# A change to a kernel

A Trainium2 kernel in Tile. Each change is traced through the code before it is run; then its result is given, and at the end why.

## The inputs

From the reference program:

~~~python
kernel_name = 'mk_adaln_d1_jaxref_r8_9aa6c8'
~~~

The reference program's inputs, by name, type and shape:

~~~text
L0_attn_u: float32 [4, 512, 256]
L0_attn_W_in: float32 [4640, 256]
L0_attn_conv_w: float32 [4352, 1, 4]
L0_attn_conv_b: float32 [4352]
L0_attn_z_bias: float32 [256]
L0_attn_D: float32 [32]
L0_attn_W_out: float32 [256, 256]
L0_ffn_W1: float32 [1024, 256]
L0_ffn_W2: float32 [256, 1024]
L0_ffn_W3: float32 [1024, 256]
L0_c: float32 [4, 256]
L0_wmod: float32 [256, 1536]
~~~

## The kernel

This version passes the check below. Parts that the changes do not touch are left out, as marked.

~~~python
from contextlib import ExitStack
from heapq import heappop, heappush
from itertools import count
import re
import ml_dtypes
import numpy as np
import concourse.bacc as bacc
import concourse.bass as bass
import concourse.tile as tile
from concourse import mybir
from concourse.bass_utils import run_bass_kernel_spmd
F32 = mybir.dt.float32
F32R = mybir.dt.float32r
BF16 = mybir.dt.bfloat16
AF = mybir.ActivationFunctionType
ALU = mybir.AluOpType
PSUM = bass.MemoryType.PSUM
DRAM = bass.MemoryType.DRAM
NB, S, DM = 4, 512, 256
NH, HD = 32, 8
Q = 64
NC = S // Q
# ... lines 23 to 29 stand in the diff
    def __getitem__(self, key):
        key = key if isinstance(key, tuple) else (key,)
        shape, dims, at = [], self.dims, self.at
        new, lo, first = [], 0, at[:2] if at else None
        for d, n in enumerate(self.shape):
            k = key[d] if d < len(key) else slice(None)
            if isinstance(k, slice):
                r = range(*k.indices(n))
                start, step, size = r.start, r.step, len(r)
                shape.append(size)
            else:
                start, step, size = k, 1, None
            if dims:
                if d == 0:
                    first = (at[0] + start, at[0] + start + (size or 1))
                    if size is not None:
                        new.append(0)
                else:
                    lo += start * dims[d]
                    if size is not None:
                        new.append(dims[d] * step)
        if dims:
            base = at[2] + lo
            top = base + 1 + sum((n - 1) * w for n, w in zip(shape, new) if w)
            at = (*first, base, top)
            dims = new if new and new[0] == 0 else None
        return View(self.tile, self.chain + (("__getitem__", (key,)),), dims, at, shape)
    def _step(self, name, args, shape, **kw):
        return View(self.tile, self.chain + ((name, args, kw),), None, self.at, shape)
    def rearrange(self, pattern, **kw):
        old, new = [[g.strip("()").split() for g in re.findall(r"\([^)]*\)|\S+", side)] for side in pattern.split("->")]
        size = dict(kw)
        for names, n in zip(old, self.shape):
            for name in names:
                if name not in size and all(o in size for o in names if o != name):
                    size[name] = n // int(np.prod([size[o] for o in names if o != name]))
        return self._step("rearrange", (pattern,), [int(np.prod([size[o] for o in names])) for names in new], **kw)
    def unsqueeze(self, d):
        return self._step("unsqueeze", (d,), [*self.shape[:d], 1, *self.shape[d:]])
    def to_broadcast(self, shape):
        return self._step("to_broadcast", (shape,), list(shape))
    def bitcast(self, dtype):
        return View(self.tile, self.chain + (("bitcast", (dtype,), {}),), self.dims, self.at, self.shape)
    def apply(self, fn, shape):
        return View(self.tile, self.chain + ((None, (fn,), {}),), None, self.at, shape)
    def count(self):
        return int(np.prod(self.shape[1:]))
    def real(self):
        r = self.tile.get()
        for name, args, *kw in self.chain:
            if name is None:
                r = args[0](r)
            elif name == "__getitem__":
                r = r[args[0]]
            else:
# ... lines 85 to 93 stand in the diff
        return self.made
    def view(self):
        dims = [0] + [int(np.prod(self.shape[d + 1 :])) for d in range(1, len(self.shape))]
        return View(self, (), dims, (0, self.shape[0], 0, int(np.prod(self.shape[1:]))), self.shape)
class Op:
    def __init__(self, engine, when, seq):
        self.engine, self.when, self.seq = engine, when, seq
        self.calls, self.hold, self.lag, self.form, self.tables = [], 0.0, 0.0, None, None
        self.deps, self.waits, self.followers = {}, 0, []
        self.start = self.ready = None
        self.filler, self.bytes = False, 0
class Engine:
    def __init__(self, plan, name, real):
# ... lines 107 to 128 stand in the diff
        stack = ExitStack()
        self.merge = True
        stack.callback(self.apart)
        return stack
    def apart(self):
        self.merge, self.open = False, None
    merge = False
    def add(self, engine, method, args, kw):
        out, rest = args[0], [a for a in (*args[1:], *kw.values()) if isinstance(a, View)]
        kind = kw.pop("kind", None)
        op = self.open
        same = op is not None and op.engine is engine and engine.name == "PE" and (
            self.merge or op is self.ops[-1] and op.root is out.tile)
        if not same:
            op = Op(engine, self.now, len(self.ops))
            op.root = out.tile if isinstance(out, View) else None
            self.ops.append(op)
            self.open = op
        offset = op.hold
        for v in rest:
            self.touch(op, v, False, offset)
        if isinstance(out, View):
            self.touch(op, out, True, offset)
        op.calls.append((method, args, kw))
        self.price(op, engine.name, method, args, kw, kind)
        return op
    def price(self, op, e, method, args, kw, kind):
        if e == "PE":
            ns, op.form = KINDS[kind]
            op.hold += ns
# ... lines 159 to 167 stand in the diff
        scalars = sum(v.count() == 1 for v in [*ins[1:], *kw.values()] if isinstance(v, View))
        if e == "ACT":
            if method == "dma_start":
                op.hold, op.lag = 560, 2500
                return
            op.hold = 50 + 0.8333 * n + (0 if ins and ins[0].tile.psum else 43) + 92 * scalars
            op.lag = 118
            f = args[2]
            op.tables = {AF.Ln: 1, AF.Exp: 0, AF.Tanh: 0}.get(f)
        elif e == "DVE":
            op.hold = 64 + 1.042 * n + 61 * scalars
            if method == "tensor_tensor_scan":
                op.hold += 1.03 * n
            elif method in ("tensor_copy", "memset"):
                op.hold = 64 + 0.53 * n if method == "tensor_copy" and n < 1500 else 64 + 0.28 * n
            op.lag = 85
        else:
            op.hold = (1050 if n == S - 3 else 60 + 2.32 * n if method == "tensor_tensor" else 60 + 1.0 * n)
            if method == "tensor_tensor" and ALU.pow in args:
                op.hold = 1000
# ... lines 188 to 200 stand in the diff
            if prior is op or not (write or wrote or t.psum and prior.engine is not op.engine):
                continue
            if at and view.at and (at[1] <= view.at[0] or view.at[1] <= at[0] or at[3] <= view.at[2] or view.at[3] <= at[2]):
                if not (t.psum and prior.engine is not op.engine):
                    continue
            if prior.engine is op.engine and not wrote:
                self.depend(op, prior, None)
            else:
                self.depend(op, prior, offset)
        t.uses.append((op, view.at, write))
    def depend(self, op, prior, offset):
        old = op.deps.get(prior, -1)
# ... lines 213 to 218 stand in the diff
                d.followers.append(o)
        names = ("PE", "ACT", "DVE", "POOL", "SP")
        free, avail = dict.fromkeys(names, 0.0), {n: [] for n in names}
        form, table, line, ring = 0, 0, 0.0, []
        fillers = [o for o in self.ops if o.filler]
        todo = sorted((o for o in self.ops if not o.filler), key=lambda o: (o.when, o.seq))
        head = 0
        for o in todo:
            if not o.waits:
                o.ready = 0.0
                avail[o.engine.name].append(o)
        order, left = [], len(todo)
        while left:
            while todo[head].start is not None:
                head += 1
            limit = todo[head].when + self.window
            best = None
            for n in names:
                c = [o for o in avail[n] if o.when <= limit]
                if c:
                    at = max(free[n], min(o.ready for o in c))
                    if best is None or at < best[0]:
                        best = at, n, c
            at, n, c = best
            if n == "SP" and len(ring) >= 8:
                at = max(at, ring[-8])
            c = [o for o in c if o.ready <= at + self.slack.get(n, 0.0)]
            if n == "PE":
                if fillers and at - free[n] > 300 and fillers[0].root.after.first.start is None:
                    o = fillers.pop(0)
                    o.start = max(free[n], 2000.0)
# ... lines 250 to 263 stand in the diff
                table = o.tables
            o.start = at
            avail[n].remove(o)
            free[n] = at + o.hold
            end = at + o.hold + o.lag
            if n == "SP":
# ... lines 270 to 277 stand in the diff
            left -= 1
            for f in o.followers:
                off = f.deps[o]
                if off is None:
                    r = o.start
                else:
                    r = o.end - off + (60 if f.engine is not o.engine else 35)
                    if f.engine.name == "POOL" and n != "POOL":
                        r += 90
                    if f.engine is o.engine and n in ("PE", "SP"):
                        r = o.start if n == "PE" else o.end
                f.ready = r if f.ready is None else max(f.ready, r)
                f.waits -= 1
                if not f.waits and not f.filler:
                    avail[f.engine.name].append(f)
        self.order = sorted(order, key=lambda o: o.start)
        return max(o.end for o in todo)
    def issue(self):
        real = lambda a: a.real() if isinstance(a, View) else a
        for o in self.order:
            for method, args, kw in o.calls:
                getattr(o.engine.real, method)(*map(real, args), **{k: real(v) for k, v in kw.items()})
def mamba_ffn(tc, ctx, u, c_t, wmod, win_t, cw, cb, zb, dsk, wo_t, w13_t, w2_t,
              k_ident, k_reset, k_dl, k_dr, k_had, k_own, out):
    nc = tc.nc
    plan = Plan(slack=SLACK, retile=RETILE, window=WINDOW)
    ve, ac, gp, pe, sp = [Engine(plan, n, e) for n, e in (("DVE", nc.vector), ("ACT", nc.scalar), ("POOL", nc.gpsimd),
                                                          ("PE", nc.tensor), ("SP", nc.sync))]
    E = ctx.enter_context
    NL = 6
    plan.now = -20.0
    et = mybir.EngineType
    E(tc.manual_schedule(engines={et.SP, et.PE, et.DVE, et.Activation, et.Pool}))
    const_pool = E(tc.tile_pool(name="const", bufs=1))
    wk = E(tc.tile_pool(name="wk", bufs=2))
    dram_pool = E(tc.tile_pool(name="dram", bufs=1, space=DRAM))
    ps_p = E(tc.tile_pool(name="ps_p", bufs=3, space=PSUM))
    ps_m = E(tc.tile_pool(name="ps_m", bufs=3, space=PSUM))
    ps_1 = E(tc.tile_pool(name="ps_1", bufs=1, space=PSUM))
    class Fixed:
        def __init__(self, pool):
# ... lines 319 to 333 stand in the diff
        return t
    def work(shape, name, tag, bufs=2, dtype=F32):
        return plan.tile(lambda: wk.tile(shape, dtype, name=name, tag=tag, bufs=bufs), shape, tag, bufs)
    def mtile(shape, name):
        return bank(ps_m, shape, name, "m", 3)
    def ptile(name):
        return bank(ps_p, [128, S], name, "p", 3)
    def load_x(which, b, src, step=4):
        t = work([128, 4, DM], f"x{which}{b}", "x", 1)
        for n in range(0, 4, step):
            sp.dma_start(t[:, n : n + step], src[:, n : n + step])
# ... lines 345 to 347 left out
    x_in = {0: load_x(0, 0, tok_rows(u[0]), 2)}
# ... lines 349 to 355 left out
    for _ in range(FILLERS):
        plan.open = None
        pe.matmul(zeros, idle[:, :128], idle, start=True, stop=True, kind="b512").filler = True
    plan.open = None
    c_sb = cload(c_t.rearrange("(k p) b -> p k b", p=128), [128, 2, NB], "c_sb")
    msc = const.tile([128, 8, NB], F32, name="msc")
    gdr = dram.tile([NB, 2, DM], F32, name="gdr")
    th = const.tile([128, 2, NB], F32, name="th")
    ac.activation(th, c_sb, AF.Tanh, scale=0.5)
    sc = const.tile([128, 2, NB], F32, name="sc")
# ... lines 366 to 368 left out
    def load_mod(grp, eng, *tag):
        t = wms[grp] = work([128, 2, DM], f"wm{grp}", *tag)
        eng.dma_start(t, wmod[:, DM * grp : DM * grp + DM].rearrange("(k p) c -> p k c", p=128))
        return t
    wms = {}
    for grp in (0, 1):
        load_mod(grp, sp, "bt", 6)
    ident = cload(k_ident, [128, 128], "ident", sp)
    def modulation(which):
        pm = mtile([128, 4, NB], f"pm{which}")
        for w in range(2):
            wm = wms[3 * which + w]
            for k in range(2):
                for kk in range(2):
                    pe.matmul(pm[:, 2 * w + k], wm[:, kk, 128 * k : 128 * k + 128], sc[:, kk],
                              start=(kk == 0), stop=(kk == 1), kind="tiny")
        ve.tensor_copy(msc[:, 4 * which : 4 * which + 2], pm[:, 0:2])
        ve.tensor_scalar(msc[:, 4 * which + 2 : 4 * which + 4], pm[:, 2:4], 1.0, None, ALU.add)
    def gates():
        pg = mtile([128, 512], "pg")
        for n, grp in enumerate((2, 5)):
            wm = wms[grp]
# ... lines 391 to 398 stand in the diff
        ve.scalar_tensor_tensor(gr, sg, -1.0, gr, ALU.add, ALU.mult)
        after(2, sp.dma_start, gdr, gr.rearrange("b (n d) -> b n d", n=2))
    modulation(0)
    def load_gate(which, b):
        t = work([128, DM], f"gate{which}{b}", "gate")
        sp.dma_start(t, gdr.apply(lambda r: bass.AP(r.tensor, r.offset + (2 * b + which) * DM, [[0, 128], [1, DM]]), [128, DM]))
        return t
    wds = const.tile([128, NB, 4, 2, NH], F32, name="wds")
    hzb = const.tile([128, 2], F32, name="hzb")
    xpad = const.tile([128, 2, NC, 4, 32], F32, name="xpad")
    sts = [const.tile([128, NC - 1, 4, 32], F32, name=f"sts{pp}") for pp in range(2)]
# ... lines 410 to 412 left out
    dls = [const.tile([94, 8, 128], BF16, name=f"dl{n}") for n in range(2)]
    drs = [const.tile([94, 4, S], BF16, name=f"dr{n}") for n in range(2)]
    kdl = const.tile([94, 128], BF16, name="kdl")
    kdr = const.tile([94, S], BF16, name="kdr")
    def spread_constants(n):
        ve.tensor_copy(dls[n], kdl.unsqueeze(1).to_broadcast([94, 8, 128]))
        ve.tensor_copy(drs[n][:88], kdr[:88].unsqueeze(1).to_broadcast([88, 4, S]))
    def fetch(src, c0, width, name, tag="stage", bufs=3):
        ts = []
        for k in range(2):
            t = work([128, width], f"{name}{k}_{c0}", tag, bufs)
            sp.dma_start(t, src[128 * k : 128 * k + 128, c0 : c0 + width])
            ts.append(t)
        return ts
    def split(dst, ts, e=ac):
        for k, t in enumerate(ts):
            d = dst[:, :, k]
            if e is ac:
# ... lines 431 to 436 left out
    wo = const.tile([128, 2, 2, DM], F32R, name="wo")
    wq = {}
    def fetch_quad(n, half, **kw):
        return fetch(win_t[:, 544 + 1024 * n : 544 + 1024 * n + 1024], 512 * half, 512, f"wq{n}", **kw)
    def split_quad(n, half, ts, e=ac):
        wq[n, half] = work([128, 2, 2, 512], f"wq{n}{half}", "wq", 4, F32R)
        split(wq[n, half], ts, e)
    def load_quad(n, half):
        split_quad(n, half, fetch_quad(n, half))
# ... lines 446 to 450 left out
    def load_wo():
        for k in range(2):
            st = work([128, 512], f"wo{k}", "stage", 3)
            sp.dma_start(st[:, :DM], wo_t[128 * k : 128 * k + 128])
            ve.tensor_scalar(st[:, :DM], st[:, :DM], 0.5, None, ALU.mult)
            ve.tensor_copy(wo[:, 0, k], st[:, :DM])
            gp.tensor_tensor(wo[:, 1, k], st[:, :DM], wo[:, 0, k].bitcast(F32), ALU.subtract)
    w2d = dram.tile([128, 8, 2, DM], F32, name="w2d")
    w2s = {}
    def prepare_w2(cc):
        src, dst = [work([128, 8, 64], f"w2{v}{cc}", "stage", 3) for v in "ab"]
        sp.dma_start(src, w2_t[cc])
        for h in (1, 2, 4):
            v = "p (x two h) d -> p two x h d"
            s_, d_ = src.rearrange(v, two=2, h=h), dst.rearrange(v, two=2, h=h)
            ve.tensor_tensor(d_[:, 0], s_[:, 0], s_[:, 1], ALU.add)
            gp.tensor_tensor(d_[:, 1], s_[:, 0], s_[:, 1], ALU.subtract)
            src, dst = dst, src
        w2s[cc] = src
    def finish_w2(cc):
        src = w2s.pop(cc)
        ph = mtile([128, 8, 64], f"hd{cc}")
        pe.matmul(ph, had, src, start=True, stop=True, kind="had")
# ... lines 474 to 502 left out
    def modulate(b, which, xn):
# ... lines 504 to 506 left out
        for k in range(2):
            for t in range(4):
                pe.transpose(pts[k][:, 128 * t : 128 * t + 128], xn[:, t, 128 * k : 128 * k + 128], ident, kind="turn")
        full = [work([128, S], f"hf{which}{b}{k}", "hf") for k in range(2)]
# ... lines 511 to 519 left out
    def spill(name, tiles):
        d = dram.tile([128, 2, 2, S], F32, name=name)
        for k in range(2):
            after(2, sp.dma_start, d[:, k], tiles[k].bitcast(F32))
        return d
    def refill(name, d):
        ts = []
        for k in range(2):
            t = work([128, 2, S], f"{name}{k}", "ht", 6, F32R)
            sp.dma_start(t.bitcast(F32), d[:, k])
            ts.append(t)
        return ts
    ht, htd, h2d, x2d, ygd = {}, {}, {}, {}, {}
    wdec, p_dr, p_dr3, p_end = {}, {}, {}, {}
    xns, fulls, phss, dfs = {}, {}, {}, {}
    def prologue(b, part, fill=None):
        if part == 0:
            if b not in x_in:
                x_in[b] = load_x(0, b, tok_rows(u[b]))
            xns[b] = normalize(b, 0, x_in.pop(b))
        elif part == 1:
            fulls[b], ht[0, b] = modulate(b, 0, xns.pop(b))
            htd[b] = spill(f"htd{b}", ht[0, b])
        elif part == 2:
            full = fulls.pop(b)
            acc = mtile([128, 3, 128], f"pa{b}")
            pa, sums, rest = acc[:, 0], acc[:, 1], acc[:, 2]
            for k in range(2):
                for t in range(4):
                    pe.matmul(pa[32 * t : 32 * t + 32], wa[:, k], full[k][:, 128 * t : 128 * t + 128],
                              start=(k == 0), stop=(k == 1), skip_group_check=True, tile_position=(0, 32 * t), kind="sums")
# ... lines 551 to 555 left out
                fill()
            ve.scalar_tensor_tensor(pa, pa, 0.0, e, ALU.max, ALU.add)
            ve.tensor_tensor_scan(sums, reset, pa, 0.0, ALU.mult, ALU.subtract)
            parts = work([128, 3, 128], f"parts{b}", "parts", 1, BF16)
            ve.tensor_copy(parts[:, 0], sums)
            ve.tensor_tensor(rest, sums, parts[:, 0], ALU.subtract)
            ve.tensor_copy(parts[:, 1], rest)
            ve.tensor_tensor(parts[:, 2], rest, parts[:, 1], ALU.subtract)
            phs = phss[b] = work([128, 128], f"phs{b}", "phs", 1)
            ac.activation(phs, sums, AF.Copy)
# ... lines 566 to 572 stand in the diff
            df = dfs[b] = work([128, 128], f"df{b}", "df", 1)
            p_c = phs.rearrange("p (c l) -> p c l", l=Q)
            ve.tensor_tensor(df.rearrange("p (c l) -> p c l", l=Q), p_c[:, :, Q - 1 :].to_broadcast([128, 2, Q]),
                             p_c, ALU.subtract)
            ac.activation(df, df, AF.Exp)
        else:
            pw = mtile([128, 128], f"pw{b}")
            pe.transpose(pw, dfs.pop(b), ident, kind="turn")
            wdec[b] = wds[:, b]
            for q in range(2):
# ... lines 583 to 591 stand in the diff
        v = work([128, S], "cv", "cv", 3)
        ac.activation(v, ps, AF.Copy, scale=w[:, 0:1])
        ve.scalar_tensor_tensor(dst[:, 1:], ps[:, : S - 1], w[:, 2:3], dst[:, 1:], ALU.mult, ALU.add)
        ve.scalar_tensor_tensor(dst[:, 2:], ps[:, : S - 2], w[:, 1:2], dst[:, 2:], ALU.mult, ALU.add)
        gp.tensor_tensor(dst[:, 3:], dst[:, 3:], v[:, : S - 3], ALU.add)
    units = [(i, b) for i in range(2) for b in range(NB)]
# ... lines 598 to 610 stand in the diff
        return i, b, (k // 4) % 2, k % 4
    lts, bcs, ccs, bts, exs, des, xcs, xds, dcs, stt, pys, zts = ({} for _ in range(12))
    def load_d(m):
        n, pp = divmod(m, 2)
        i, b = units[n]
# ... lines 616 to 624 stand in the diff
        pe.matmul(pl, dls[k // 8 % 2][:, 2 * g + pp], drs[pp][:, g], start=True, stop=True, kind="b512")
        lts[k] = work([128, S], f"l{k}", "l", NL)
        ac.activation(lts[k], pl, AF.Exp)
    def project(k, half):
        i, b, pp, g = where(k)
        w = wq[2 * i + pp, g // 2]
        tl = 2 + 8 * (2 * i + pp) + 2 * g
        dct, nm, nb = ((bcs, "bc", 3), (ccs, "cc", 8))[half]
        pb = ptile(f"p{nm}{k}")
        proj(pb, w, 256 * (g % 2) + 128 * half, ht[i, b])
        dct[k] = work([128, S], f"{nm}{k}", nm, nb)
        conv(pb, tl + half, dct[k])
    def attend(k):
        ks = (k - 1, k)
        pgs = [mtile([128, S], f"pG{n}") for n in ks]
        with plan.together():
            for c in range(NC):
                for n, pg in list(zip(ks, pgs))[::-1]:
                    for j in range(2):
                        i, o = 64 * j, 64 * (j ^ (n % 2))
                        r, l = slice(i, i + 64), slice(Q * c, Q * c + Q)
                        pe.matmul(pg[o : o + 64, l], bcs[n][r, l], ccs[n][r, l], start=True, stop=True,
                                  tile_position=(i, o), kind="quad")
        for n, pg in zip(ks, pgs):
            ve.tensor_tensor(lts[n], pg, lts[n], ALU.mult)
    def turn_b(k):
        bc = bcs[k]
        pt = mtile([128, 4, 128], f"bT{k}")
        for t in range(4):
            pe.transpose(pt[:, t], bc[:, 128 * t : 128 * t + 128], ident, kind="turn")
        bts[k] = work([128, 4, 128], f"bt{k}", "bt", 6)
        ac.activation(bts[k], pt, AF.Copy)
# ... lines 657 to 666 stand in the diff
        ex = exs[n]
        ac.activation(ex, ex, AF.Exp)
        de = work([128, 16, NC], f"dx{n}", "dx", 1)
        ac.activation(de.rearrange("p (a g j) c -> p a g (j c)", a=2, g=4),
                      des.pop(n).rearrange("p (g a j) c -> p a g (j c)", a=2, g=4), AF.Exp)
        ac.activation(de[:, :, 0:1], de[:, :, 0:1], AF.Copy, scale=0.0)
        dc = dcs[n] = work([128, 16, HD, NC], f"dc{n}", "dc", 1)
        ac.activation(dc, de.unsqueeze(2).to_broadcast([128, 16, HD, NC]), AF.Copy)
    def x_proj(n):
        i, b = units[n]
# ... lines 677 to 680 left out
    def x_part2(n):
        xds[n] = []
        for hf in range(2):
            xd = work([128, 4, 2, Q], f"xd{n}{hf}", "xd", 2)
            xch = xcs[n][:, 256 * hf : 256 * hf + 256].rearrange("p (c l) -> p c l", l=Q)
            ac.activation(xd, xch.unsqueeze(2).to_broadcast([128, 4, 2, Q]), AF.Copy)
            xds[n].append(xd)
    def x_part3(n):
        i, b = units[n]
        for hf, xd in enumerate(xds.pop(n)):
            pt = mtile([128, 4, 128], f"xt{n}{hf}")
            for c in range(4):
                pe.transpose(pt[:, c], xd[:, c].rearrange("p r l -> p (r l)"), ident, kind="turn")
            v = xpad[:, :, 4 * hf : 4 * hf + 4, :, :16].rearrange("p a c g x -> p a (c g) x")
            v = v.apply(lambda r: bass.AP(r.tensor, r.offset, [r.ap[0], [r.ap[1][0] + 16, 2], *r.ap[2:]]), [128, 2, 16, 16])
            ve.tensor_tensor(v, pt.rearrange("p c (g a x) -> p a (c g) x", g=4, a=2),
                             own[:, 0].unsqueeze(1).unsqueeze(1).to_broadcast([128, 2, 16, 16]), ALU.mult)
            for t in range(2):
                ve.tensor_tensor(xwz[:, 2 * hf + t].rearrange("p h q x -> p q h x"),
                                 pt[:, 2 * t : 2 * t + 2].rearrange("p q (h x) -> p q h x", x=8),
                                 wdec[b][:, 2 * hf + t, :, 16 * i : 16 * i + 16]
                                 .unsqueeze(3).to_broadcast([128, 2, 16, 8]), ALU.mult)
    def states(m):
        pp = m % 2
        pst = mtile([128, 4, 128], f"ps{m}")
        for t in range(4):
            for g in range(4):
                pe.matmul(pst[32 * g : 32 * g + 32, t], xwz[:, t, 4 * g + 2 * pp : 4 * g + 2 * pp + 2].rearrange("p h q x -> p (h q x)"),
                          bts[4 * m + g][:, t], start=True, stop=True, tile_position=(0, 32 * g), kind="sums")
# ... lines 710 to 713 left out
    def intra(m):
        n, pp = divmod(m, 2)
        if pp == 0:
            pys[n] = bank(ps_1, [128, S], f"py{n}", "y"), bank(ps_1, [128, S], f"pi{n}", "yi")
        py = pys[n][0]
        for c in range(NC):
            for g in range(4):
                l = slice(Q * c, Q * c + Q)
                pe.matmul(py[32 * g : 32 * g + 32, l], xpad[:, pp, c, g], lts[4 * m + g][:, l],
                          start=(pp == 0 and c == 0), stop=(pp == 1), skip_group_check=True,
                          tile_position=(0, 32 * g), kind="outs")
        for g in range(4):
            lts.pop(4 * m + g)
    def turn_states(m):
        n, pp = divmod(m, 2)
        st = stt.pop(m)
        pt = mtile([128, 4, 16, NC], f"sT{m}")
        for t in range(4):
            pe.transpose(pt[:, :, :, 2 * t : 2 * t + 2].rearrange("p g (h x) q -> p (g h) q x", h=2), st[:, t], ident, kind="turn")
        sn = work([128, 4, 16, NC], f"sn{m}", "xd", 2)
        ve.tensor_tensor_scan(sn.rearrange("p g x c -> p (g x c)"),
                              dcs[n][:, 8 * pp : 8 * pp + 8].rearrange("p h x c -> p (h x c)"),
# ... lines 736 to 739 left out
    def inter(m):
        n, pp = divmod(m, 2)
# ... lines 742 to 747 left out
                          tile_position=(0, 32 * g), kind="outs")
        for g in range(4):
            ccs.pop(4 * m + g)
    def gate_z(n):
# ... lines 752 to 763 left out
        py, pi = pys.pop(n)
# ... lines 765 to 786 left out
    def finish_unit(n, part):
# ... lines 788 to 804 left out
        elif i == 1 and part == 3:
            _, h2 = modulate(b, 1, xns.pop(b))
            h2d[b] = spill(f"h2d{b}", h2)
    wf = {}
    def load_ffn(h, *c0s):
# ... lines 810 to 821 left out
    sp.dma_start(kdr, k_dr)
    q10 = fetch_quad(1, 0, **early)
    zb_sb = cload(zb, [128, 2], "zb_sb", sp)
    d_sb = cload(dsk, [128, 2], "d_sb", sp)
    own = cload(k_own, [128, 4, 16], "own", sp)
    q11 = fetch_quad(1, 1)
    had = cload(k_had, [128, 128], "had", sp)
    prologue(0, 0)
    split_quad(0, 0, q00)
    prologue(0, 1)
    x_in[1] = load_x(0, 1, tok_rows(u[1]))
    prologue(0, 2)
# ... lines 834 to 837 left out
    load_d(0)
    for k in range(AHEAD):
        for half in range(2):
            project(k, half)
        if k == 1:
            split_quad(1, 0, q10)
    x_proj(0)
    split_quad(1, 1, q11)
    prologue(0, 3)
    for k in range(LOOK_P):
        prep_l(k)
    h2 = {}
    w2h = []
    def ffn_up(b, f):
# ... lines 852 to 859 left out
        hi = work([128, S], f"fh{b}{f}", "cc", 8, F32R)
        lo = work([128, S], f"fl{b}{f}", "cc", 8, F32R)
        ac.activation(hi, t, AF.Copy)
        (ve if (b, f) == (NB - 1, 7) else gp).tensor_tensor(lo, t, hi.bitcast(F32), ALU.subtract)
        return hi, lo
    def ffn_down(b, f, hid, pds):
        for t in range(4):
            tok = slice(128 * t, 128 * t + 128)
            for m, (a, w_) in enumerate(PASSES):
                pe.matmul(pds[t // 2][:, t % 2], hid[a][:, tok], w2h[f][:, w_],
                          start=(f == 0 and t % 2 == 0 and m == 0), stop=(f == 7 and m == 2),
                          skip_group_check=True, kind="f256")
    def ffn_out(b, pds, gb, x2):
        w = 1 if b == NB - 1 else 2
        for t in range(0, 4, w):
            e = ve if b == NB - 1 and t >= 2 else gp
            o = work([128, 2, DM], f"fo{b}{t}", "ot", 2)
            pd = pds[t // 2][:, t % 2 : t % 2 + w]
            ve.tensor_tensor(o[:, :w], pd, gb.unsqueeze(1).to_broadcast([128, w, DM]), ALU.mult)
            e.tensor_tensor(x2[:, t : t + w], x2[:, t : t + w], o[:, :w], ALU.add)
            sp.dma_start(tok_rows(out[b])[:, t : t + w], x2[:, t : t + w])
    hid, pds, x2, gb = {}, {}, {}, {}
    def up(s_):
        hid[s_] = ffn_up(s_ // 8, s_ % 8)
    def down(s_):
        b, f = divmod(s_, 8)
        if f == 0:
            pds[b] = [bank(ps_1, [128, 2, DM], f"pd{v}{b}", v) for v in ("y", "yi")]
        ffn_down(b, f, hid.pop(s_), pds[b])
    def load_out(b):
        x2[b], gb[b] = load_x(2, b, x2d[b]), load_gate(1, b)
    def out_ffn(b):
# ... lines 892 to 898 stand in the diff
        h2[b] = refill(f"h2{b}", h2d[b])
    def next_ht(b):
        ht[1, b] = refill(f"hr{b}", htd[b])
    def next_mods(*grps):
        for grp in grps:
            load_mod(grp, sp, "stage", 3)
    def preload(b):
        x_in[b] = load_x(0, b, tok_rows(u[b]))
# ... lines 907 to 972 stand in the diff
def _constants():
    p = np.arange(128)
    reset = np.tile((p % Q != 0).astype(np.float32), (128, 1))
    l, c = np.arange(S) % Q, np.arange(S) // Q
    dl = np.zeros((94, 128), BF)
    dl[:64] = np.arange(64)[:, None] == (p % Q)[None, :]
    dr = np.zeros((94, S), BF)
    dr[:64] = np.where(l[None, :] < np.arange(64)[:, None], -1e30, 0.0)
    for part in range(3):
        dr[64 + 8 * part : 72 + 8 * part] = -1.0 * (np.arange(NC)[:, None] == c[None, :])
        for j in range(2):
            dl[88 + 3 * j + part] = p // Q == j
    had = np.array([[1.0]])
    while had.shape[0] < 128:
        had = np.block([[had, had], [had, -had]])
    own = (p // 64)[:, None, None] ^ (np.arange(4) % 2)[None, :, None] == (np.arange(16) // 8)[None, None, :]
    return dict(k_own=own.astype(np.float32), k_ident=np.eye(128, dtype=np.float32), k_reset=reset, k_dl=dl, k_dr=dr,
                k_had=(had / 64.0).astype(np.float32))
def kernel(L0_attn_u, L0_attn_W_in, L0_attn_conv_w, L0_attn_conv_b, L0_attn_z_bias, L0_attn_D, L0_attn_W_out,
# ... lines 992 to 995 left out
    for i in range(2):
        for pp in range(2):
            for g in range(4):
                for base in (256, 2304):
                    h = 16 * i + 4 * g + 2 * pp
                    n = np.arange(128)
                    order.append(base + 64 * h + (n ^ 64 if g % 2 else n))
# ... lines 1003 to 1008 left out
    arrays = dict(
# ... lines 1010 to 1018 left out
        w13_t=A(np.stack([np.asarray(w).reshape(8, 128, DM) for w in (L0_ffn_W1, L0_ffn_W3)], 1).reshape(2 * HF, DM).T),
# ... lines 1020 to 1023 left out
    aps = {n: nc.dram_tensor(n, v.shape, BF16 if v.dtype == BF else F32, kind="ExternalInput").ap() for n, v in arrays.items()}
    out = nc.dram_tensor("out_y", (NB, S, DM), F32, kind="ExternalOutput").ap()
# ... lines 1026 to 1031 left out
~~~

## The check

Each version is built for the chip and then run in the instruction-level simulator with its race detector on. The run must end, and the outputs must be finite and agree with the reference within bounds. A version can fail by a data race, a semaphore race, a deadlock, NaN or inf, wrong values, a read of memory that it has not written, or a refusal by the build. The simulator fills memory that was never written with NaN and refuses most reads of bytes that still belong to an earlier tile. Tile gives a tile its slot at its first write; tiles of one tag take their slots in the order in which the code first writes them, while other ready work may be reordered; a deadlock over slots is found when the kernel is built. The race detector takes semaphore waits and drains, with what follows from them, as order. Queue order serves between TensorE's matmuls and transposes, except in the row-tile case below; on another engine it does not order a compute instruction's write after an earlier compute instruction's read, whatever the distance. It also counts as data races, when nothing orders them, two engines on one PSUM bank and 32-partition quadrant, reads included; two matmuls from different row tiles of one tiling mode into one bank and quadrant; and two Pool instructions in which different Q7 cores both read or both write the same 16 partitions, the cores being counted from each operand's start partition. A wait on an engine's compute instruction covers its earlier compute instructions. Most reads of SBUF or PSUM bytes last written under another tensor's name are refused, padding included.

## Change 1, to the kernel above

~~~diff
--- before.py
+++ after.py
@@ -23,7 +23,7 @@
 HF = 1024
 EPS = 1e-5
 BF = ml_dtypes.bfloat16
-SLACK, RETILE, WINDOW, FILLERS = dict(PE=100.0), 0.5, 6.0, 60
+SLACK, RETILE, WINDOW, FILLERS = dict(PE=60.0), 0.6, 10.0, 60
 class View:
     def __init__(self, tile, chain=(), dims=None, at=None, shape=None):
         self.tile, self.chain, self.dims, self.at, self.shape = tile, chain, dims, at, shape
@@ -85,9 +85,9 @@
                 r = getattr(r, name)(*args, **kw[0])
         return r
 class Tile:
-    def __init__(self, make, shape, psum=False):
-        self.make, self.shape, self.psum = make, list(shape), psum
-        self.made, self.uses, self.behind, self.first, self.next = None, [], None, None, None
+    def __init__(self, make, shape, psum=False, outside=False):
+        self.make, self.shape, self.psum, self.outside = make, list(shape), psum, outside
+        self.made, self.uses, self.first = None, [], None
     def get(self):
         if self.made is None:
             self.made = self.make()
@@ -107,22 +107,21 @@
         self.plan, self.name, self.real = plan, name, real
     def __getattr__(self, method):
         return lambda *args, **kw: self.plan.add(self, method, args, kw)
-KINDS = dict(f512=(229, 0), f256=(119, 0), turn=(109, 0), b512=(216, 0), quad=(30, 1), outs=(33, 2), sums=(54, 2),
+KINDS = dict(f512=(229, 0), f256=(119, 0), turn=(109, 3), b512=(216, 0), quad=(31.3, 1), outs=(29.3, 2), sums=(56, 2),
              tiny=(224, 0), had=(960, 0), gate=(432, 0))
+def retiling(a, b):
+    if a == b or {a, b} == {0, 3}:
+        return 0
+    return (100 if a in (1, 2) else 80) if b in (1, 2) else 140 if b == 3 else 215
 class Plan:
     def __init__(self, slack, retile, window):
         self.ops, self.now, self.open, self.tags = [], 0.0, None, {}
         self.slack, self.retile, self.window = slack, retile, window
-    def tile(self, make, shape, tag=None, bufs=1, psum=False):
-        t = Tile(make, shape, psum)
+    def tile(self, make, shape, tag=None, bufs=1, psum=False, outside=False):
+        t = Tile(make, shape, psum, outside)
         if tag:
-            ring = self.tags.setdefault(tag, [])
-            if len(ring) >= bufs:
-                t.behind = ring[-bufs]
-            if ring:
-                t.next = ring[-1]
-                ring[-1].after = t
-            ring.append(t)
+            t.due, t.bufs = self.now, bufs
+            self.tags.setdefault(tag, []).append(t)
         return t.view()
     def together(self):
         self.open = None
@@ -159,9 +158,13 @@
             op.lag = 165
             return
         if e == "SP":
-            n = args[0].count() * args[0].shape[0] if isinstance(args[0], View) else args[1].count() * args[1].shape[0]
-            op.bytes = 4 * n
-            op.hold, op.lag = 560, 0
+            store = not isinstance(args[0], View) or args[0].tile.outside
+            v = args[1] if store else args[0]
+            op.bytes = 4 * v.count() * v.shape[0] / (110 if store else 280)
+            if kind:
+                op.bytes = min(op.bytes, 400)
+            op.delay = kind or (2000 if store else 1700)
+            op.hold, op.lag = 500, 0
             return
         n = args[0].count()
         ins = [a for a in args[1:] if isinstance(a, View)]
@@ -188,13 +191,9 @@
             op.lag = 45
     def touch(self, op, view, write, offset):
         t = view.tile
+        assert write or t.outside or any(w for *_, w in t.uses), "nothing has been written to this tile"
         if t.first is None:
             t.first = op
-            for prior in ([] if t.behind is None else {id(o): o for o, *_ in t.behind.uses}.values()):
-                if not prior.filler:
-                    self.depend(op, prior, 0.0)
-            if t.next is not None and t.next.first not in (None, op) and not t.next.first.filler:
-                self.depend(op, t.next.first, None)
         if t.first is not op and not op.filler and not t.first.filler:
             self.depend(op, t.first, None)
         for prior, at, wrote in t.uses:
@@ -213,6 +212,16 @@
         if old == -1 or old is None or offset is not None and offset < old:
             op.deps[prior] = offset
     def schedule(self):
+        for ring in self.tags.values():
+            ring.sort(key=lambda t: t.due)
+            for n, t in enumerate(ring):
+                prior = {o: 0.0 for o, *_ in ring[n - t.bufs].uses} if n >= t.bufs else {}
+                if n:
+                    ring[n - 1].after = t
+                    prior.setdefault(ring[n - 1].first, None)
+                for o, offset in prior.items():
+                    if o is not t.first and not o.filler and not t.first.filler:
+                        self.depend(t.first, o, offset)
         for o in self.ops:
             o.waits = len(o.deps)
             for d in o.deps:
@@ -250,14 +259,14 @@
                     free[n] = o.start + o.hold
                     order.append(o)
                     continue
-                o = min(c, key=lambda o: (o.when + self.retile * (o.form != form) + 4e-3 * max(0.0, o.ready - at) / 10, o.seq))
+                o = min(c, key=lambda o: (o.when + self.retile * (retiling(form, o.form) > 0) + 4e-3 * max(0.0, o.ready - at) / 10, o.seq))
             elif n == "ACT":
                 o = min(c, key=lambda o: (o.when + 1.0 * (o.tables not in (None, table)), o.seq))
             else:
                 o = min(c, key=lambda o: (o.when, o.seq))
             at = max(free[n], o.ready)
             if n == "PE":
-                at += 92 * (o.form != form)
+                at += retiling(form, o.form)
                 form = o.form
             if n == "ACT" and o.tables not in (None, table):
                 at += 1290
@@ -270,8 +279,8 @@
                 if len(ring) >= 8:
                     o.start = at = max(at, ring[-8])
                     free[n] = at + o.hold
-                line = max(line, at + 1000) + o.bytes / 190
-                end = line + 1200
+                line = max(line, at) + o.bytes
+                end = line + o.delay
                 ring.append(end)
             o.end = end
             order.append(o)
@@ -319,15 +328,17 @@
             self.pool = pool
         def tile(self, shape, dtype, name):
             t = self.pool.tile(shape, dtype, name=name)
-            return plan.tile(lambda: t, shape)
+            return plan.tile(lambda: t, shape, outside=self.pool is dram_pool)
     const, dram = Fixed(const_pool), Fixed(dram_pool)
     def bank(pool, shape, name, tag, bufs=1):
         return plan.tile(lambda: pool.tile(shape, F32, name=name, tag=tag), shape, tag, bufs, True)
     agenda, now, ids = [], [0], count()
-    def at_time(t, fn, *args):
-        heappush(agenda, (t, next(ids), fn, args))
+    def at_time(t, due, fn, *args):
+        heappush(agenda, (t, next(ids), due, fn, args))
     def after(dt, fn, *args):
-        at_time(now[0] + dt, fn, *args)
+        at_time(now[0] + dt, plan.now + dt, fn, *args)
+    def at(t, kind, fn, *args):
+        at_time(t + R[kind], t + T[kind], fn, *args)
     def cload(src, shape, name, eng=ac):
         t = const.tile(shape, F32, name=name)
         eng.dma_start(t, src)
@@ -391,8 +402,8 @@
             for kk in range(2):
                 pe.matmul(pg[:NB, 256 * n : 256 * n + 256], sc[:, kk], wm[:, kk],
                           start=(kk == 0), stop=(kk == 1), kind="gate")
-        gr = work([NB, 512], "gr", "l", NL)
-        sg = work([NB, 512], "sg", "l", NL)
+        sg = work([NB, 512], "sg", "hf")
+        gr = work([NB, 512], "gr", "hf")
         ve.tensor_scalar(sg, pg[:NB], 0.0, 2.0, ALU.is_ge, ALU.mult)
         ac.activation(gr, pg[:NB], AF.Abs)
         ve.tensor_scalar(gr, gr, 0.25, None, ALU.max)
@@ -566,7 +577,7 @@
             p_dr3[b] = dram.tile([NH, 3, S], BF16, name=f"p3{b}")
             p_dr[b] = dram.tile([NH, S], F32, name=f"pd{b}")
             p_end[b] = dram.tile([NH, NC], F32, name=f"pend{b}")
-            sp.dma_start(p_dr3[b].rearrange("h r (t l) -> t h r l", t=4), parts)
+            sp.dma_start(p_dr3[b].rearrange("h r (t l) -> t h r l", t=4), parts, kind=3000)
             after(1, write_sums, b, phs)
         elif part == 3:
             phs = phss.pop(b)
@@ -583,9 +594,9 @@
                 ac.activation(wdec[b][:, :, q], pw.rearrange("p (t h) -> p t h", h=NH), AF.Copy,
                               scale=own[:, 0, 8 * q : 8 * q + 1])
     def write_sums(b, phs):
-        sp.dma_start(p_dr[b].rearrange("h (t l) -> t h l", t=4), phs)
+        sp.dma_start(p_dr[b].rearrange("h (t l) -> t h l", t=4), phs, kind=4300)
         for t in range(4):
-            sp.dma_start(p_end[b][:, 2 * t : 2 * t + 2], phs[32 * t : 32 * t + 32, Q - 1 :: Q])
+            sp.dma_start(p_end[b][:, 2 * t : 2 * t + 2], phs[32 * t : 32 * t + 32, Q - 1 :: Q], kind=5800)
     def conv(ps, tl, dst):
         w = cw_sb[:, tl]
         ac.activation(dst, ps, AF.Identity, bias=cb_sb[:, tl : tl + 1], scale=w[:, 3:4])
@@ -598,13 +609,23 @@
     NP = 64
     LOOK_P = 1
     AHEAD = 2
+    R = dict(
+        attend=0.12, turn_b=0.13, prep_l=-1.31, proj_b=-1.11, proj_c=-1, load_d=-3.13,
+        states=-0.03, intra=0.1, turn=1.47, inter=2.53,
+        x_proj=1.32, x0=-1.5, x1=2.12, x2=3.46, x3=3.77, gate_z=5.89, fin0=3.54, fin1=3.96, fin2=4.99, fin3=6.63,
+        pro0=-11.83, pro1=-7.06, pro2=-4.93, pro3=-4.48, pro4=-3.88, next_ht=-3.77, pro04=0.27,
+        quads=1.55, xz1=32.3, wo=19.68, mod=18.99, w2=40.89, wf0=56.74, wf1=62.02, wf2=62.29,
+        load_w2=63.01, first_h2=59.14, lag=4.89, next_h2=-2.27, load_x=-10.97,
+        spread=0.3, up=0.8, load_out=8.94, out=11.89,
+    )
     T = dict(
         attend=0.12, turn_b=0.13, prep_l=-1.31, proj_b=-1.11, proj_c=-1, load_d=-3.13,
         states=-0.03, intra=0.1, turn=1.47, inter=2.53,
         x_proj=1.32, x0=-1.5, x1=2.12, x2=3.46, x3=3.77, gate_z=5.89, fin0=3.54, fin1=3.96, fin2=4.99, fin3=6.63,
         pro0=-11.83, pro1=-7.06, pro2=-4.93, pro3=-4.48, pro4=-3.88, next_ht=-3.77, pro04=0.27,
         quads=1.55, xz1=32.3, wo=19.68, mod=18.99, w2=40.89, wf0=56.74, wf1=62.02, wf2=62.29,
-        load_w2=63.01, w2tag=0, w2gp=0, first_h2=59.14, lag=4.89, next_h2=-2.27,
+        load_w2=63.01, first_h2=59.14, lag=4.89, next_h2=-2.27, load_x=-10.97,
+        spread=0.3, up=0.8, load_out=8.94, out=11.89,
     )
     def where(k):
         i, b = units[k // 8]
@@ -616,9 +637,9 @@
         t = p_dr3[b]
         if pp == 0:
             src = t.apply(lambda r: bass.AP(r.tensor, r.offset + 16 * i * 3 * S, [[Q, 3 * NC], [3 * S, 16], [1, Q]]), [24, 16, Q])
-            sp.dma_start(dls[n % 2][64:88], src)
+            sp.dma_start(dls[n % 2][64:88], src, kind=2200)
         src = t.apply(lambda r: bass.AP(r.tensor, r.offset + (16 * i + 2 * pp) * 3 * S, [[S, 6], [12 * S, 4], [1, S]]), [6, 4, S])
-        sp.dma_start(drs[pp][88:94], src)
+        sp.dma_start(drs[pp][88:94], src, kind=2200)
     def prep_l(k):
         i, b, pp, g = where(k)
         pl = mtile([128, S], f"pl{k}")
@@ -657,10 +678,10 @@
     def x_fetch(n):
         i, b = units[n]
         exs[n] = work([128, S], f"ex{n}", "ex")
-        sp.dma_start(exs[n], p_dr[b].apply(lambda r: bass.AP(r.tensor, r.offset + 16 * i * S, [[S, 16], [0, 8], [1, S]]), [128, S]))
+        sp.dma_start(exs[n], p_dr[b].apply(lambda r: bass.AP(r.tensor, r.offset + 16 * i * S, [[S, 16], [0, 8], [1, S]]), [128, S]), kind=3600)
         des[n] = work([128, 16, NC], f"de{n}", "de", 1)
         sp.dma_start(des[n], p_end[b].apply(lambda r: bass.AP(r.tensor, r.offset + 16 * i * NC,
-                                                              [[0, 128], [NC, 16], [1, NC]]), [128, 16, NC]))
+                                                              [[0, 128], [NC, 16], [1, NC]]), [128, 16, NC]), kind=3800)
     def x_part1(n):
         x_decays(n)
     def x_decays(n):
@@ -892,7 +913,7 @@
         ffn_out(b, pds.pop(b), gb.pop(b), x2.pop(b))
     def load_w2():
         for f in range(8):
-            t = work([128, 2, DM], f"w2h{f}", *(("w2h", 8) if T["w2tag"] else ("l", NL) if f < NL else ("bc", 3)), F32R)
+            t = work([128, 2, DM], f"w2h{f}", *(("l", NL) if f < NL else ("bc", 3)), F32R)
             sp.dma_start(t.bitcast(F32), w2d[:, f])
             w2h.append(t)
     def next_h2(b):
@@ -907,66 +928,66 @@
     def xz1():
         split_xz(1, fetch_xz(1))
     for m in range(16):
-        at_time(4 * m + 4 + T["states"], states, m)
-        at_time(4 * m + 4 + T["intra"], intra, m)
-        at_time(4 * m + 4 + T["turn"], turn_states, m)
-        at_time(4 * m + 4 + T["inter"], inter, m)
+        at(4 * m + 4, "states", states, m)
+        at(4 * m + 4, "intra", intra, m)
+        at(4 * m + 4, "turn", turn_states, m)
+        at(4 * m + 4, "inter", inter, m)
         if m:
-            at_time(4 * m + T["load_d"], load_d, m)
+            at(4 * m, "load_d", load_d, m)
     for k in range(NP):
         if k % 2:
-            at_time(k + T["attend"], attend, k)
-        at_time(k + T["turn_b"], turn_b, k)
+            at(k, "attend", attend, k)
+        at(k, "turn_b", turn_b, k)
         if k >= AHEAD:
-            at_time(k + T["proj_b"], project, k, 0)
-            at_time(k + T["proj_c"], project, k, 1)
+            at(k, "proj_b", project, k, 0)
+            at(k, "proj_c", project, k, 1)
         if k >= LOOK_P:
-            at_time(k + T["prep_l"], prep_l, k)
+            at(k, "prep_l", prep_l, k)
     for n, (i, b) in enumerate(units):
         if n:
-            at_time(8 * n + T["x_proj"], x_proj, n)
-        at_time(8 * n + T["x0"] if n else 1.2, x_fetch, n)
+            at(8 * n, "x_proj", x_proj, n)
+        at(8 * n + (0 if n else 2.6), "x0", x_fetch, n)
         if i == 0 and n > 1:
-            at_time(8 * n + T["pro0"] - 2.5, preload, b)
-        at_time(8 * n + T["x1"], x_part1, n)
-        at_time(8 * n + T["x2"], x_part2, n)
-        at_time(8 * n + T["x3"], x_part3, n)
-        at_time(8 * n + T["gate_z"], gate_z, n)
+            at(8 * n, "load_x", preload, b)
+        at(8 * n, "x1", x_part1, n)
+        at(8 * n, "x2", x_part2, n)
+        at(8 * n, "x3", x_part3, n)
+        at(8 * n, "gate_z", gate_z, n)
         for part in range(4):
-            at_time(8 * n + 8 + T[f"fin{part}"], finish_unit, n, part)
+            at(8 * n + 8, f"fin{part}", finish_unit, n, part)
         if n and i == 0:
             for part in range(5):
-                at_time(8 * n + T[f"pro{part}"], prologue, b, part)
+                at(8 * n, f"pro{part}", prologue, b, part)
         if i == 1:
-            at_time(8 * n + T["next_ht"], next_ht, b)
-    at_time(T["pro04"], prologue, 0, 4)
+            at(8 * n, "next_ht", next_ht, b)
+    at(0, "pro04", prologue, 0, 4)
     def spread_second():
         spread_constants(1)
-    at_time(0.3, spread_second)
+    at(0, "spread", spread_second)
     for (n, half), t in zip(((2, 0), (2, 1), (3, 0), (3, 1)), (27, 28, 31, 32)):
-        at_time(t + T["quads"], load_quad, n, half)
-    at_time(T["xz1"], xz1)
-    at_time(T["wo"], load_wo)
+        at(t, "quads", load_quad, n, half)
+    at(0, "xz1", xz1)
+    at(0, "wo", load_wo)
     for n, grps in enumerate(((3, 4), (2, 5))):
-        at_time(T["mod"] + 3 * n, next_mods, *grps)
-        at_time(T["mod"] + 3 * n + 2, *((modulation, 1), (gates,))[n])
+        at(3 * n, "mod", next_mods, *grps)
+        at(3 * n + 2, "mod", *((modulation, 1), (gates,))[n])
     for cc in range(4):
-        at_time(T["w2"] + 5 * cc, prepare_w2, cc)
-        at_time(T["w2"] + 5 * cc + 3, finish_w2, cc)
-    at_time(T["wf0"], load_ffn, 0, 0)
-    at_time(T["wf1"], load_ffn, 0, 512)
-    at_time(T["wf2"], load_ffn, 1, 0, 512)
-    at_time(T["load_w2"], load_w2)
+        at(5 * cc, "w2", prepare_w2, cc)
+        at(5 * cc + 3, "w2", finish_w2, cc)
+    at(0, "wf0", load_ffn, 0, 0)
+    at(0, "wf1", load_ffn, 0, 512)
+    at(0, "wf2", load_ffn, 1, 0, 512)
+    at(0, "load_w2", load_w2)
     for s_ in range(8 * NB):
-        at_time(NP + s_ + 0.8, up, s_)
-        at_time(NP + s_ + T["lag"], down, s_)
+        at(NP + s_, "up", up, s_)
+        at(NP + s_, "lag", down, s_)
     for b in range(NB):
-        at_time(NP + 8 * b + T["lag"] + 4.1, load_out, b)
-        at_time(NP + 8 * b + T["lag"] + 7.05, out_ffn, b)
-        at_time(NP + 8 * b + T["next_h2"] if b else T["first_h2"], next_h2, b)
+        at(NP + 8 * b, "load_out", load_out, b)
+        at(NP + 8 * b, "out", out_ffn, b)
+        at(NP + 8 * b if b else 0, "next_h2" if b else "first_h2", next_h2, b)
     while agenda:
-        now[0], _, fn, args = heappop(agenda)
-        plan.now, plan.open = now[0], None
+        now[0], _, plan.now, fn, args = heappop(agenda)
+        plan.open = None
         fn(*args)
     plan.schedule()
     plan.issue()
~~~

### Trace

1. Hunks in order.
- Constants: PE slack 100→60, RETILE 0.6, WINDOW 10; planner ordering only.
- `Tile` gains `outside`, loses `behind` and `next`.
- `KINDS` costs, form 3 for "turn", new `retiling()`; cost model.
- `Plan.tile` stores `t.due, t.bufs`; ring edges leave it.
- SP `price`: store test, `op.bytes`, `op.delay`, `kind`.
- `touch`: new assert; slot edges removed.
- `schedule`: sorts each tag ring by `due`, adds slot edges.
- PE choice and SP end time use the new costs.
- `Fixed.tile` passes `outside` for DRAM.
- `at_time`/`after`/`at`: trace time from `R`, due time from `T`.
- `gates`: `sg`, `gr` move from tag "l" (6 slots) to "hf" (2 slots), order swapped.
- `kind=` on seven `dma_start` lines.
- New `R`; new keys `load_x`, `spread`, `up`, `load_out`, `out`.
- `load_w2` drops the `w2tag` branch.
- Agenda rewritten through `at`.

2. Does the agenda keep its times? `R` and `T` print identical values, so `plan.now` equals `now[0]`, and `after` gives both the same `dt`. Old against new:
- `x_fetch(0)`: 1.2 → 2.6−1.5 = 1.1.
- `spread` 0.3 and `up` 0.8: equal.
- `load_out`: 4.89+4.1 = 8.99 → 8.94; `out_ffn`: 11.94 → 11.89.
- `preload`: 8n−11.83−2.5 = 8n−14.33 → 8n−10.97.
- `first_h2`: `at(0, "first_h2")` = 59.14, equal.
- `load_w2` with `w2tag=0` took the branch that remains.

3. `preload` now lands after `prologue(b, 0)`. For n=2: `pro0` at 16−11.83 = 4.17, preload at 5.03. For n=3: 12.17, then 13.03. At 4.17 `if b not in x_in:` is true, so the prologue calls `load_x` itself and `x_in.pop(b)` hands the tile to `normalize`; x for batch 2 is loaded before it is read. At 5.03 `preload` makes a second tile `x02`, tag "x", one slot, stores it in `x_in[2]`, and no printed line pops it again. The same happens for batch 3 at 13.03.

4. Does the unread tile break the "x" ring? Order: x02 (4.17, read by `normalize`), x02 duplicate (5.03), next "x" tile. The duplicate's DMA waits for the readers of x02 through `ring[n - t.bufs].uses`; the next tile waits for the duplicate's only use, its DMA, which depends on nothing later. Tile releases a tile after all its accessors, here one write. No cycle forms and the bytes are a full `[128, 4, DM]` write. Is the repeated name refused? `work([128, S], "cv", "cv", 3)` passes the name "cv" on every `conv` call, so repeated names build. If `finish_unit` (left out) reads `x_in`, the duplicate holds the same `u[b]` rows. The cost is one spare DMA each.

5. The ring edges in `schedule`. `due` is `plan.now` at creation: −20 for setup tiles, then non-decreasing heap times; `ring.sort` is stable, so the ring is creation order. Edges: all users of `ring[n - bufs]` with offset 0.0, and `ring[n-1].first` with `None`. The old code saw only uses recorded before the first touch; the new set is a superset. A later-traced use of `ring[n-bufs]` that depends on tile n would form a cycle; where the tag has one slot, or its other slots are all held, it would also have been a slot deadlock under Tile.

6. Tiles first written out of creation order? `prepare_w2` writes `src` ("a") then `dst` ("b"). `attend` creates `pG{k-1}`, `pG{k}` and writes them reversed, but inside `plan.together()` one op holds both, so `o is not t.first` skips the edge. The old passing order created `gr` first and wrote `sg` first, which the new ring would have chained as sg-after-gr; the swap to `sg`, `gr` matches `ve.tensor_scalar(sg, ...)` then `ac.activation(gr, ...)`. `full[0]`, `full[1]` writes in `modulate` are left out. `ring[n - 1].first` could be `None` only for an untouched tile; none is printed. The filler test reads `.root.after`, now set in `schedule` before the loop.

7. `sg`, `gr` on "hf". Shape `[4, 512]` f32 is 2048 bytes per partition, the same as `[128, S]` f32, so the slot size is unchanged; both calls use `bufs=2`. `gates` runs at 18.99+3+2 = 23.99. The last earlier "hf" pair is `modulate(3, 0)` at 24−7.06 = 16.94, popped in part 2 at 24−4.93 = 19.07 and read by the `pa` matmuls. So `sg` takes full[0]'s slot and `gr` full[1]'s once those finish; none of them needs `gdr`. Both are live together in `scalar_tensor_tensor(gr, sg, ...)`: two tiles, two slots.

8. Next "hf" users. `modulate(b, 1)` runs at `i == 1, part == 3`: n=4, 40+6.63 = 46.63. Its full[1] waits for the `gdr` store, traced at 25.99, which reads `gr` and depends only on the gate chain. Those ops carry earlier `when` and planner edges put them first. Freed "l" slots only ease `prep_l`. Both SBUF inputs of the `scalar_tensor_tensor` start at partition 0, and the ACT and DVE reads of `pg` are chained by `t.psum and prior.engine is not op.engine`.

9. The new assert. It passes for writes, DRAM tiles (`t.outside`) and tiles with an earlier recorded write. In `add`, inputs are touched before the output, so an in-place first op would trip it. Printed in-place ops include `pa` after its matmuls, `df` and `de` after a write, `gr` after `ac.activation(gr, ...)`, `lts[n]` after `prep_l`, `st`, `ex` and `x2` after a DMA, `dst` in `conv` after `ac.activation(dst, ...)`. `idle` and the `xpad`/`sts` fills are in lines left out; an unwritten read there would already be NaN or refused.

10. `x_fetch(0)` at 1.1 needs `p_dr[0]`, `p_end[0]` written first. `prologue(0, 2)` runs in setup with `now[0] = 0`, so `after(1, write_sums, ...)` pops at 1.0, before 1.1; its due is −19. The store is recorded first, and `touch` orders the load behind it. The setup `spill` store pops at 2 with due −18 and creates no tile, so no ring is reordered.

11. `load_out` at 64+8b+8.94 precedes `out_ffn` at +11.89; `down` for f=7 sits at 64+8b+7+4.89 = +11.89, the same time. Tie or rounding? b=0: `down(7)` is 71+4.89, `out` is 64+11.89, both near 75.89. If `out_ffn` popped first it would read `pds` before the last accumulation was traced.

12. Doubles: 4.89 has spacing 2^-50, 11.89 has 2^-49, the sum in [64,128) has 2^-46. Both sums round a value within 2^-50 of 64+8b+11.89 onto the same grid; they differ only near a midpoint. 0.89·2^46: 2^46 = 70368744177664, ×89 = 6262818231812096, /100 leaves fraction 0.96, which is 0.46 grid steps from a midpoint, against errors of at most 1/16 step. All four b (75.89 to 99.89) share binade and fraction, so the times are equal. The tie goes to `next(ids)`: the `down` loop is pushed first. `down` is traced before `out_ffn`.

13. `kind` is removed by `kw.pop("kind", None)` before `op.calls.append`, so no DMA receives it; direct `sp.dma_start` calls also pass through `add`. In `price`, `args[1]` is a View for every printed store (`x2`, `gr`, `parts`, `phs`, and `tiles[k].bitcast(F32)` in `spill`). `op.delay` is set for every SP op.

14. The wider window changes issue order, but `issue` follows start times that respect all edges, and Tile places the semaphores on that order. Equal starts on PE keep `order` position by stable sort, and `free[n]` advances by `hold`.

15. Weighing. No printed line gives a certain fault. The riskiest points are the `out_ffn`/`down` tie, closed by step 12 and the push order, and the "hf" reuse, closed by `prior = {o: 0.0 ... ring[n - t.bufs].uses}`. Remaining risk lies in left-out lines under the new order. The forecast is a pass.

Verdict before the run: it passes the check (chance of passing: 77 in 100).

### Result

The version read memory that it had not written, or went out of bounds.

~~~text
RuntimeError: Attempt to read data for sbuf tensor ht001_270 (id: 59) accessed memory that's uninitialized
~~~

## Trying a fix

The message names `ht001_270`, the second of batch 0's modulated tiles; id 59 is its SBUF tensor. Its bytes were unwritten when read. In `schedule`, a follower's ready time is `o.end - off + 60`, where `off` is how far into a merged TensorE operation the read lies. With `f512` at 229, the fourth matmul sits at 687 and the sixth at 1145. A 512-column VectorE write lasts 64 + 533.5 + 85 = 682.5, so a sixth-matmul read gives start + 682.5 - 1145 + 60, which precedes the producer's start. `depend` has by then replaced any `None` edge. `sorted(order, key=lambda o: o.start)` then issues the reader first, and Tile sees no write to wait for. The changed prices likely exposed this. The repair must keep a follower's start from preceding any producer's, for every edge.

~~~diff
--- before.py
+++ after.py
@@ -291,5 +291,5 @@
                     r = o.start
                 else:
-                    r = o.end - off + (60 if f.engine is not o.engine else 35)
+                    r = max(o.start, o.end - off + (60 if f.engine is not o.engine else 35))
                     if f.engine.name == "POOL" and n != "POOL":
                         r += 90
~~~

With the clamp no follower starts before its producer. A follower enters `avail` only after its producers are in `order`, and the sort is stable, so equal starts keep the producer first. Program order then respects every recorded edge. No tile, slot or byte count changes. The remaining risk is a different fault behind this one, such as slot order in a left-out line or the duplicate `x` load, or an unwritten read from a line not printed. Chance of passing: 77 in 100.

The patched version passed the check.

The run bears out that the missing lower bound on a follower's start was the fault, and the patched version was not run on a chip. The patch cures it and keeps every line of the change; it gives up only planned starts that precede a producer's. That a VectorE instruction wrote the tile and that the sixth matmul read it are guesses at left-out lines. Which of the new prices, slack, retile or window values exposed the fault was not tested.

## Why change 1 failed

The rule comes from the code: `issue` emits instructions in the order of planned starts, and Tile derives dependencies from that emitted order, so a reader emitted before its writer gets no wait.

The same line stands in the passing kernel, where only timing protected it: other inputs or `free["PE"]` likely held the group back.

A chip would be harmed too, since no wait holds the matmul back until the write.

The trace in hindsight. Step 14 went wrong: "`issue` follows start times that respect all edges". It assumed that a follower's ready time is never below its producer's start, without evaluating the printed `r = o.end - off + (60 if ... else 35)`. Setting a late read's `off` against the `hold + lag` of a short writer would have shown `r < o.start`. Step 14 looked only at ties on PE.

Step 1 filed the new constants as "planner ordering only", but here that ordering is the program order. Step 9's assert checks recording order, not issue order, so it gave no cover. Step 15 ranked the `out_ffn` tie and the "hf" reuse as riskiest; neither is what the message reports.

Step 2's "`plan.now` equals `now[0]`" is too wide: it does not hold for the `after` calls made in setup, whose due times step 10 itself gives as −19 and −18 against pop times 1 and 2. The spare `preload` load of steps 3 and 4 remains in the patched version, which passed.

To carry over. When a kernel emits instructions sorted by start times from its own planner, and a change retunes costs, slack or window, check that every dependency formula keeps the follower's start from preceding the producer's, with ties resolved producer first, above all where an offset inside a merged op is subtracted.
